# A change to a kernel

A Trainium2 kernel in raw Bass. Each change is traced through the code before it is run; then its result is given, and at the end why.

## The kernel

This version passes the check below. Parts that the changes do not touch are left out, as marked.

~~~python
from contextlib import ExitStack
import concourse.bass as bass
from concourse import mybir
F32 = mybir.dt.float32
F32R = mybir.dt.float32r
F16 = mybir.dt.float16
ALU = mybir.AluOpType
ACT = mybir.ActivationFunctionType
AX = mybir.AxisListType
P = 128
BATCH, SEQ, D = 8, 128, 512
KC = D // P
# ... lines 13 to 18 left out
QT_OPS = 5
# ... lines 20 to 44 left out
class AttentionSems:
    def __init__(self, sem, normed):
# ... lines 47 to 53 left out
        else:
            self.qcp_done, self.qt_done, self.qthi_done, self.qlo_done = (
                sem(n) for n in ("qcp_done", "qt_done", "qthi_done", "qlo_done"))
# ... lines 57 to 83 left out
        self.olo_done = sem("olo_done")
# ... lines 85 to 108 left out
def kv_tile(L, g, b):
    two, three = later(L, g, b, 2), later(L, g, b, 3)
    return three if three is not None and three[0] is L0 else two if two is not None and two[0] is L1 else None
# ... lines 112 to 126 left out
def q_low_written(g, b):
    if first_group(g, b):
        return b + 1
    return g * (NT // 2 * QT_OPS) + (NT - NT // 2 * QT_OPS + (b // 2 + 1) * QT_OPS)
# ... lines 131 to 142 left out
def beside(L, g, b):
    norm = lora = second = None
    if is_at(L, g, L0, 0) and b + EARLY + 2 < NT:
        norm = (0, b + EARLY + 2)
    if is_at(L, g, L0, L0.groups - 1) or is_at(L, g, L1, 0):
        n = b if L is L0 else NT + b
        norm, lora, second = ((1, n - 2) if 0 <= n - 2 < NT else None,
# ... lines 150 to 153 left out
    return norm, lora, second
def scales_ahead(L, g, b):
    return is_at(L, g, L0, L0.groups - 1) and b == NT - 4
def build(nc, a):
    with ExitStack() as ctx:
# ... lines 159 to 282 left out
        bank = [ctx.enter_context(nc.psum_tensor(f"bank{i}", [P, 512], F32)) for i in range(8)]
# ... lines 284 to 309 left out
        lora_rsum, lora_prob, lora_scaled, lora_turned = (
            sem(f"lora_{n}") for n in ("rsum", "prob", "scaled", "turned"))
# ... lines 312 to 319 left out
        def load_context(eng, t):
            src = a["ctx_t"].rearrange("(k p) n -> p k n", p=P)
            eng.dma_start(context_slot(t), src[:, :, t * P:(t + 1) * P]).then_inc(in_ctx[t % CS], 16)
# ... lines 323 to 355 left out
        def qT_moves(L):
            rest = P - L.hd
            first, last = chunks(bank[6][:, :], 2), bank[3][:, 0:2 * P]
            heads = [(slice(0, L.hd), slice(0, 2), first[0:L.hd].rearrange("p c (s q) -> p c s q", s=2)),
                     (slice(0, L.hd), slice(2, 3), last[0:L.hd].rearrange("p (c s q) -> p c s q", c=1, s=2))]
            for c, src in enumerate((first[L.hd:P, 0, :], first[L.hd:P, 1, :], last[L.hd:P, :])):
                heads.append((slice(rest * c, rest * (c + 1)), slice(L.oc, NH),
                              src.rearrange("p (c s q) -> p c s q", c=1, s=2)))
            return heads
# ... lines 365 to 372 left out
        def wait_prior(eng, L, g, b, pick, per):
            if not starts(g, b):
                eng.wait_ge(pick(attn[L.name]), count(g, b, per, 0))
            elif L is L1:
                eng.wait_ge(pick(attn[L0.name]), L0.tiles * per)
# ... lines 378 to 387 left out
        def _(sp):
# ... lines 389 to 407 left out
            for n, name in enumerate(("q_norm_w", "k_norm_w")):
                sp.dma_start((q_weight, k_weight)[n], a[name].partition_broadcast(P)).then_inc(in_small, 16)
            sp.dma_start(xt[:, EARLY:NB, :], x_src[:, EARLY:NB, :]).then_inc(in_x_rest, 16)
            for n, name in enumerate(("g_xattn", "g_ffn")):
# ... lines 412 to 460 left out
        def _(pe):
# ... lines 462 to 471 left out
            def tile_of(src, k, t):
                return at(src, slice(None), k, slice(t * P, (t + 1) * P))
# ... lines 474 to 476 left out
            def norm_turn(n, t):
                pe.wait_ge(norm[n].xn, t + 1)
                if n == 0 and t >= 2:
                    pe.wait_ge(norm[0].lo, 1 if t == 2 else t)
                if n == 3 and t >= 1 and t != NT - 2:
                    pe.wait_ge(norm[3].lo, t)
                b = bank[norm_bank(n, t)]
                for k in range(KC):
                    last = pe.transpose(b[:, k * P:(k + 1) * P], xn[xn_slot(n, t)][:, k * P:(k + 1) * P], ident[:, :])
                last.then_inc(norm[n].turned, 1)
            def kv_proj(L, g, b, sources=(0, 1)):
# ... lines 488 to 499 left out
                for i in sources:
                    src = (cT, xT)[i]
# ... lines 502 to 506 left out
                    for k in range(KC):
                        if tile == 0 and i == 0 and k % 2 == 0:
                            pe.wait_ge(s.wkv_lo, gb * 2 + (k // 2 + 1))
                        last = mm3(out, tile_of(src, k, tile), cols(wkv, k, L.kvw), start=k == 0, stop=k == KC - 1)
# ... lines 511 to 537 left out
            def q_turned(L, g, b, half):
                s = attn[L.name]
                gb, tile = g + b // NT, b % NT
                if half == 0:
                    pe.wait_ge(s.qlo_done, q_low_written(*earlier(L, g, b)[1:]))
# ... lines 543 to 571 left out
            def scores(L, g, b):
# ... lines 573 to 576 left out
                else:
                    pe.wait_ge(s.klo_done, count(g, b, 1, 1))
                    pe.wait_ge(s.qlo_done, q_low_written(g, b))
# ... lines 580 to 586 left out
            def values(L, g, b, second=None):
                s = attn[L.name]
                if second is not None:
                    pe.wait_ge(norm[2].lo, second + 1)
                for i in range(2):
                    pe.wait_ge(s.cast_done[i], count(g, b, 2, 2))
                if not starts(g, b):
                    pe.wait_ge(s.olo_done, count(g, b, L.op, 0))
                elif L is L1:
                    pe.wait_ge(attn[L0.name].olo_done, L0.tiles)
# ... lines 597 to 601 left out
            def project(L, g, b, beside_norm=None):
                s = attn[L.name]
                gb, tile = g + b // NT, b % NT
                pe.wait_ge(s.olo_done, count(g, b, L.op, L.op))
                if beside_norm is not None and norm_bank(*beside_norm) == 5:
                    pe.wait_ge(norm[beside_norm[0]].lo, beside_norm[1] + 1)
                if not starts(g, b):
                    pe.wait_ge(s.yadd_done, count(g, b, 1, 0))
                elif L is L1:
                    pe.wait_ge(attn[L0.name].yadd_done, L0.tiles)
                for c in range(L.oc):
                    if tile == 0:
                        pe.wait_ge(s.wo_lo, gb * L.oc + (c + 1))
                    last = mm3(bank[5][:, :], at(oT, slice(None), c, slice(None)),
                               at(wo, slice(None), c, slice(None)), start=c == 0, stop=c == L.oc - 1)
                last.then_inc(s.y_done, 1)
            def lora_project(t):
                pe.wait_ge(norm[1].lo, t + 1)
                if t >= 1:
                    pe.wait_ge(lora_added, t)
                pe.wait_ge(lw_lo, 2)
                for k in range(KC):
                    last = mm3(bank[2][:, 0:LW], tile_of(xT, k, t), at(lw, slice(None), k, slice(None)),
                               start=k == 0, stop=k == KC - 1)
                last.then_inc(lora_proj, 1)
            def lora_turn(t):
                pe.wait_ge(lora_scaled, t + 1)
                pe.transpose(bank[2][:, 0:P], lora_act[t % 2], ident[:, :]
                             ).then_inc(lora_turned, 1)
            def lora_project_out(t):
                pe.wait_ge(lora_lo, t + 1)
                mm3(bank[2][:, :], at(tT, slice(None), 0, slice(None)),
                    at(lb, slice(None), 0, slice(None)), start=True, stop=True).then_inc(lora_out, 1)
            def step(L, g, b):
                beside_norm, lora, second = beside(L, g, b)
                one, two, three, prev = (later(L, g, b, n) for n in (1, 2, 3, -1))
                kv = kv_tile(L, g, b)
                if kv is not None:
                    kv_proj(*kv)
                if lora is not None:
# ... lines 642 to 654 stand in the diff
                    q_turned(*two, 1)
                elif three is not None:
# ... lines 657 to 664 stand in the diff
                if two is not None and two[0] is L1 and three is None:
                    k_turn(*two)
# ... lines 667 to 675 stand in the diff
            awake(22)
            norm_turn(0, 0)
            norm_turn(0, 1)
            awake(10)
            q_proj(L0, 0, 0)
            kv_proj(L0, 0, 0)
            q_proj(L0, 0, 1)
            kv_proj(L0, 0, 1)
            norm_turn(0, 2)
            kv_proj(L0, 0, 2, (0,))
            scores(L0, 0, 0)
            kv_proj(L0, 0, 2, (1,))
            norm_turn(0, 3)
            q_proj(L0, 0, 2)
            def gate_up(n):
                half, m = divmod(n, MT)
                toks = slice(half * HALF, (half + 1) * HALF)
                if m < MS:
                    pe.wait_ge(ff_cast, 2 * m + 2)
                else:
                    pe.wait_ge(in_ff[2 if m < ML else 3], 48 if m < ML else 64)
                if n < 3:
                    if n > 0:
                        pe.wait_ge(ff_hidden, n)
                    banks = (bank[6], bank[7])
                else:
                    pe.wait_ge(ff_hidden, max(n - 1, 3))
                    banks = (bank[4 + n % 2], bank[6 + n % 2])
                if n == 3:
                    pe.wait_ge(attn[L1.name].yadd_done, L1.tiles)
                if n == 4:
                    pe.wait_ge(norm[3].lo, NT)
                for w, out, done in ((ff_w(0, m), banks[0], ff_gate), (ff_w(1, m), banks[1], ff_up)):
                    for k in range(KC):
                        for i, x_part in enumerate(xT):
                            last = pe.matmul(out[:, :], w[:, k, :], x_part[:, k, toks],
                                             start=k == 0 and i == 0, stop=k == KC - 1 and i == 1)
                    last.then_inc(done, 1)
            def down(n):
# ... lines 715 to 717 left out
                for i, ready in enumerate((ff_hi, ff_lo)):
# ... lines 719 to 736 left out
            norm_turn(3, NT - 4)
# ... lines 738 to 741 left out
            norm_turn(3, NT - 3)
# ... lines 743 to 748 left out
            norm_turn(3, NT - 2)
            gate_up(3)
            norm_turn(3, NT - 1)
# ... lines 752 to 757 left out
        def _(act):
            def copy(out, in_):
                return act.activation(out, in_, ACT.Copy)
            def norm_hi(n, t):
                act.wait_ge(norm[n].turned, t + 1)
                copy(xT[0][:, :, t * P:(t + 1) * P], chunks(bank[norm_bank(n, t)][:, :], KC)
                     ).then_inc(norm[n].hi, 1)
# ... lines 765 to 809 left out
            def qt_evac(L, g, b):
                s = attn[L.name]
                act.wait_ge(s.qt_done, count(g, b, 1, 1))
                copy(flat(qT[b % 2][0])[0:L.hd, :], bank[6][0:L.hd, :]).then_inc(s.qthi_done, 1)
            def qt_two_evac(L, g, b):
                s = attn[L.name]
                act.wait_ge(s.q_done, q_projected(g, b))
                for rows, heads, src in qT_moves(L):
                    copy(qT_two[rows, 0, heads], src).then_inc(s.qthi_done, 1)
# ... lines 819 to 833 left out
            def o_evac(L, g, b):
# ... lines 835 to 837 left out
                for rows, cs, prows, pcols in head_moves(L):
                    copy(oT[0][rows, cs, :], chunks(bank[4][prows, pcols], cs.stop - cs.start)
# ... lines 840 to 845 left out
            def q_hi(L, g, k):
                s = attn[L.name]
                act.wait_ge(s.in_q, g * 32 + 32)
                for out, in_ in zip(q_block(L, g, wq[0], k), raw_q_block(L, g, k)):
# ... lines 850 to 858 left out
            def lora_act_hi(t):
                act.wait_ge(lora_turned, t + 1)
                copy(tT[0][:, 0, :], bank[2][:, 0:P]).then_inc(lora_hi, 1)
# ... lines 862 to 866 left out
            def step(L, g, b):
                beside_norm, lora, second = beside(L, g, b)
                one, two, three = (later(L, g, b, n) for n in (1, 2, 3))
                kv = kv_tile(L, g, b)
                new_kv, new_q = new_weights(L, g, b)
                new_o = b == 1
                if b == 0 and is_at(L, g, L0, L0.groups - 1):
                    s = attn[L0.name]
                    act.wait_ge(s.wq_lo, L0.groups)
                    act.wait_ge(s.wq_lo_rest, L0.groups * 3)
                    act.dma_start(chunks(raw_q[:, 0:KC * LW], KC),
                                  a["lora_w"].rearrange("(k p) n -> p k n", p=P)).then_inc(in_lora, 16)
                    act.dma_start(raw_q[:, KC * LW:KC * LW + D], a["lora_b"]).then_inc(in_lora, 16)
                if new_o and L is L1:
                    wait_prior(act, L, g, 0, lambda s: s.y_done, 1)
                    o_hi(L, g, 0)
                if new_o:
                    o_hi(L, g, 1)
                if is_at(L, g, L0, L0.groups - 1) and b == 1:
                    lora_weight_hi()
                if kv is not None:
                    kv_evac(*kv)
                load_next(L, g, b)
                if lora is not None:
                    router_exp(lora)
                if new_kv is not None:
                    kv_hi(*new_kv, 0)
                if new_o and L is L0:
                    o_hi(L, g, 2)
                if new_o and is_at(L, g, L0, 0):
                    o_hi(L, g, 3)
                if new_o and L is L1:
                    o_hi(L, g, 2)
                if second is not None and lora is None:
                    norm_hi(2, second)
                if beside_norm is not None and beside_norm[0] == 0:
# ... lines 903 to 918 stand in the diff
                    probs_high(*one, 0)
                if three is not None and three[0] is L0:
                    if one is not None:
                        probs_high(*one, 1)
                    if new_o and not is_at(L, g, L0, 0):
                        o_hi(L, g, 3)
# ... lines 925 to 930 stand in the diff
                        q_hi(*new_q, 1)
                else:
                    if three is not None and by_rows(*three):
                        q_evac(*three)
                    if three is not None and two is not None and two[0] is L1:
# ... lines 936 to 943 stand in the diff
                if three is not None and three[0] is L0:
                    q_high(*three)
                if three is not None and three[0] is L1 and not by_rows(*three) and three[2] % 2:
                    qt_two_evac(*two)
                if new_q is not None and L is L1:
                    q_hi(*new_q, 3)
                    q_hi(*new_q, 0)
                    q_hi(*new_q, 1)
                    q_hi(*new_q, 2)
# ... lines 953 to 959 stand in the diff
                    q_hi(*new_q, 3)
            gate_src, up_src = (a[n].rearrange("(k p) n -> p k n", p=P) for n in ("gate_t", "up_t"))
            def load_staged(b):
                s = attn[L1.name]
                if b == 1:
                    act.wait_ge(s.wq_lo, q_blocks(L1, L1.groups - 1, 1, 1))
                    act.wait_ge(s.wq_lo_rest, q_blocks(L1, L1.groups - 1, 3, 3))
                    act.dma_start(staged[0][0], gate_src[:, :, 0:4 * P]).then_inc(in_ff[0], 16)
                if b == 2:
                    act.dma_start(staged[0][1], up_src[:, :, 0:4 * P]).then_inc(in_ff[0], 16)
                if b == 3:
                    act.wait_ge(s.wkv_lo, L1.groups * 2)
                    act.dma_start(staged[1][0], gate_src[:, :, 4 * P:6 * P]).then_inc(in_ff[0], 16)
                    act.dma_start(staged[1][1], up_src[:, :, 4 * P:6 * P]).then_inc(in_ff[0], 16)
                if b == 4:
                    act.wait_ge(s.wo_lo, L1.groups * L1.oc)
                    act.dma_start(staged[2][0], gate_src[:, :, 6 * P:MS * P]).then_inc(in_ff[0], 16)
                    act.dma_start(staged[2][1], up_src[:, :, 6 * P:MS * P]).then_inc(in_ff[0], 16)
            def load_next(L, g, b):
                s = attn[L.name]
                if not isinstance(g, int) or g < L.groups - 1:
                    nl, ng = L, g + 1
                elif L is L0:
                    nl, ng = L1, 0
                else:
                    load_staged(b)
                    return
                if b == 3 and nl is not L:
                    act.wait_ge(lw_lo, 2)
                    load_q(act, nl, ng, 0)
                if b == 3 or b == 2 and nl is L:
                    act.wait_ge(s.wq_lo, q_blocks(L, g, 1, 1))
                    act.wait_ge(s.wq_lo_rest, q_blocks(L, g, 3, 3))
                    load_q(act, nl, ng, b - 2)
                if b == 2:
                    if raw_kv_at(nl, ng) is not raw_kv:
# ... lines 996 to 1010 left out
            norm_hi(0, 0)
# ... lines 1012 to 1016 left out
            norm_hi(0, 1)
# ... lines 1018 to 1027 left out
            norm_hi(0, 2)
# ... lines 1029 to 1034 left out
            norm_hi(0, 3)
# ... lines 1036 to 1057 left out
            norm_hi(3, NT - 4)
# ... lines 1059 to 1061 left out
            norm_hi(3, NT - 3)
# ... lines 1063 to 1066 left out
            norm_hi(3, NT - 2)
            sigmoid(3)
            norm_hi(3, NT - 1)
# ... lines 1070 to 1074 left out
        def _(dve):
            def low(out, in_, hi):
                return dve.tensor_tensor(out, in_, hi.bitcast(F32), ALU.subtract)
            def norm_stats(n, t):
                if n == 0:
                    dve.wait_ge(in_x if t < EARLY else in_x_rest, 16 if t < NB else 32)
                elif n == 1:
                    dve.wait_ge(attn[L0.name].yadd_done, L0.tiles - NT + t + 1)
                elif n == 2:
                    dve.wait_ge(lora_added, t + 1)
                else:
                    dve.wait_ge(attn[L1.name].yadd_done, L1.tiles - NT + t + 1)
                dve.bn_stats(stats[:, 6 * t:6 * t + 6], xt[:, t, :]).then_inc(norm[n].stats, 1)
                dve.wait_ge(norm[n].stats, t + 1)
                dve.bn_aggr(moments[:, 2 * t:2 * t + 2], stats[:, 6 * t:6 * t + 6]).then_inc(norm[n].moments, 1)
            def norm_scale(n, t):
                dve.wait_ge(norm[n].rstd, t + 1)
                if n in (1, 2) and t >= 1:
                    dve.wait_ge(norm[n].turned, t)
                if n in (0, 3) and t >= 2:
                    dve.wait_ge(norm[n].turned, t - 1)
                dve.tensor_scalar(xn[xn_slot(n, t)], xt[:, t, :], moments[:, 2 * t:2 * t + 1], rstd[:, t:t + 1],
                                  ALU.subtract, ALU.mult).then_inc(norm[n].xn, 1)
            def norm_low(n, t):
                sl = slice(t * P, (t + 1) * P)
                dve.wait_ge(norm[n].hi, t + 1)
                low(xT[1][:, :, sl], chunks(bank[norm_bank(n, t)][:, :], KC), xT[0][:, :, sl]
                    ).then_inc(norm[n].lo, 1)
            def context_low(t):
                sl = slice(t * P, (t + 1) * P)
                dve.wait_ge(ctx_hi, t + 1)
                low(cT[1][:, :, sl], context_slot(t), cT[0][:, :, sl]).then_inc(ctx_lo, 1)
            def kv_low(L, g, b):
                s, hd = attn[L.name], L.hd
                dve.wait_ge(s.vhi_done, count(g, b, 1, 1))
                ps = kv_bank(L, g, b)
                vhi, vlo = v_parts(L, b)
                low(vlo, chunks(ps[:, 0:2 * L.kvw], 2)[:, :, hd:L.kvw], vhi).then_inc(s.vlo_done, 1)
                if L.normed:
                    dve.wait_ge(s.kr_done, count(g, b, 1, 1))
                for i in range(2):
                    out, k_rows = kn[:, i * hd:(i + 1) * hd], ps[:, i * L.kvw:i * L.kvw + hd]
                    if L.normed:
                        dve.scalar_tensor_tensor(out, k_rows, kr[:, 2 * (b % 2) + i:2 * (b % 2) + i + 1], k_weight,
                                                 ALU.mult, ALU.mult).then_inc(s.kn_done, 1)
                    else:
                        dve.tensor_scalar(out, k_rows, float(hd) ** -0.5, None, ALU.mult).then_inc(s.kn_done, 1)
            def k_low(L, g, b):
                s = attn[L.name]
                if L.normed:
                    dve.wait_ge(s.ka_done, count(g, b, 1, 1))
                    dve.tensor_tensor(k_piece[:, 1, :], kn, k_piece[:, 0, :], ALU.subtract).then_inc(s.kb_done, 1)
                else:
                    dve.wait_ge(s.khi_done, count(g, b, 1, 1))
                    hi, lo = (w[0:L.hd, 0, :] for w in kT[b % 2])
                    low(lo, bank[7][0:L.hd, 0:KV], hi).then_inc(s.klo_done, 1)
            def qt_low(L, g, b):
                s = attn[L.name]
                dve.wait_ge(s.qthi_done, count(g, b, 1, 1))
                low(flat(qT[b % 2][1])[0:L.hd, :], bank[6][0:L.hd, :], flat(qT[b % 2][0])[0:L.hd, :]
# ... lines 1135 to 1142 stand in the diff
                dve.wait_ge(s.qa_done, count(g, b, NH, NH))
                for h in range(NH):
                    r = NH * (b % 2) + h
                    dve.scalar_tensor_tensor(q_piece[:, 1, h, :], q_bank(L, g, b)[:, h * P:(h + 1) * P], rq[:, r:r + 1],
                                             q_piece[:, 0, h, :], ALU.mult, ALU.subtract).then_inc(s.qb_done, 1)
            def row_max(L, g, b, i):
                s = attn[L.name]
                dve.wait_ge(s.s_done, count(g, b, 2, i + 1))
                pr = slice(2 * i, 2 * i + 2)
                if L.normed:
                    dve.tensor_reduce(mx[:, pr], chunks(bank[i][:, :], 2), AX.X, ALU.max, negate=True
                                      ).then_inc(s.mx_done, 1)
                    dve.wait_ge(s.mx_done, count(g, b, 2, i + 1))
                    dve.tensor_scalar(nb[:, pr], mx[:, pr], w_max[:, 2:3], None, ALU.mult).then_inc(s.nb_done, 1)
                else:
                    dve.tensor_reduce(nb[:, pr], chunks(bank[i][:, :], 2), AX.X, ALU.max, negate=True
                                      ).then_inc(s.nb_done, 1)
            def rows_inverse(L, g, b, i):
                s = attn[L.name]
                pr = slice(2 * i, 2 * i + 2)
                dve.wait_ge(s.exp_done, count(g, b, NH, 2 * i + 2))
                dve.tensor_scalar(sums_in[:, pr], sums[:, pr], 1.0 / PSCALE, None, ALU.mult).then_inc(s.sc_done, 1)
                dve.wait_ge(s.sc_done, count(g, b, 2, i + 1))
                dve.reciprocal(rs[:, pr], sums_in[:, pr]).then_inc(s.rs_done, 1)
            def probs_low(L, g, b, i):
                s = attn[L.name]
                dve.wait_ge(s.rs_done, count(g, b, 2, i + 1))
                for h in range(2):
                    n = 2 * i + h
                    dve.wait_ge(s.pa_done, count(g, b, NH, n + 1))
                    dve.scalar_tensor_tensor(piece[:, i, 1, h, :], probs[:, n, :], rs[:, n:n + 1],
                                             piece[:, i, 0, h, :], ALU.mult, ALU.subtract).then_inc(s.pb_done, 1)
            def o_low(L, g, b):
                s = attn[L.name]
                for rows, cs, prows, pcols in head_moves(L):
                    dve.wait_ge(s.ohi_done, count(g, b, L.op, L.op))
                    low(oT[1][rows, cs, :], chunks(bank[4][prows, pcols], cs.stop - cs.start),
                        oT[0][rows, cs, :]).then_inc(s.olo_done, 1)
# ... lines 1181 to 1198 left out
                dve.tensor_tensor(lora_act[t % 2].rearrange("p (h r) -> p h r", h=EXPERTS),
                                  bank[2][:, 0:P].rearrange("p (h r) -> p h r", h=EXPERTS),
                                  l8.rearrange("p (h r) -> p h r", r=1).to_broadcast([P, EXPERTS, RANK]),
                                  ALU.mult).then_inc(lora_scaled, 1)
            def lora_low(t):
                dve.wait_ge(lora_hi, t + 1)
                low(tT[1][:, 0, :], bank[2][:, 0:P], tT[0][:, 0, :]).then_inc(lora_lo, 1)
            def lora_add(t):
                dve.wait_ge(lora_out, t + 1)
                dve.scalar_tensor_tensor(xt[:, t, :], bank[2][:, :], tg_lora[:, 0:1], xt[:, t, :],
                                         ALU.mult, ALU.add).then_inc(lora_added, 1)
            def kv_lo(L, g, i):
                s = attn[L.name]
                sl = slice(i * 2 * L.kvw, (i + 1) * 2 * L.kvw)
                dve.wait_ge(s.wkv_hi, g * 2 + (i + 1))
                low(flat(wkv[1])[:, sl], raw_kv_at(L, g)[:, sl], flat(wkv[0])[:, sl]).then_inc(s.wkv_lo, 1)
            def o_lo(L, g, c):
                s = attn[L.name]
                dve.wait_ge(s.wo_hi, g * L.oc + (c + 1))
                low(wo[1][:, c, :], rawo(L)[:, c, :], wo[0][:, c, :]).then_inc(s.wo_lo, 1)
            def q_lo(L, g, k):
                s = attn[L.name]
                dve.wait_ge(s.wq_hi, q_blocks(L, g, KC, q_block_place(L, g, k)))
                for out, in_, hi in zip(q_block(L, g, wq[1], k), raw_q_block(L, g, k), q_block(L, g, wq[0], k)):
                    low(out, in_, hi).then_inc(s.wq_lo_rest, 1)
            def step(L, g, b):
                beside_norm, lora, second = beside(L, g, b)
                one, two, three, prev = (later(L, g, b, n) for n in (1, 2, 3, -1))
                prior = earlier(L, g, b) or (L, g, b)
                kv = kv_tile(L, g, b)
                next_norm, _, next_second = beside(*one)
                ahead, scaled = scales_ahead(L, g, b), scales_ahead(*prior)
                new_kv, new_q = new_weights(L, g, b)
                new_kv = new_kv if new_kv is not None and new_kv[0] is L0 else None
                new_o = L is L0 and b == 1
                if new_o:
# ... lines 1235 to 1244 stand in the diff
                    norm_scale(*beside_norm)
                if one is not None and not (L is L0 and starts(g, b)):
                    row_max(*one, 0)
                    row_max(*one, 1)
                if lora is not None:
                    lora_scale(lora)
                if new_o:
                    o_lo(L, g, 2)
                if new_o and is_at(L, g, L0, 0):
                    o_lo(L, g, 3)
                if new_kv is not None:
# ... lines 1256 to 1265 stand in the diff
                    rows_inverse(*one, 0)
                if kv is not None and kv[0] is L0:
# ... lines 1268 to 1275 stand in the diff
                    probs_low(*one, 0)
                if three is not None and kv is not None and kv[0] is L1:
                    k_low(*kv)
                if one is not None:
                    probs_low(*one, 1)
                if three is None and kv is not None:
                    k_low(*kv)
                if new_o and not is_at(L, g, L0, 0):
                    o_lo(L, g, 3)
                if new_kv is not None:
# ... lines 1286 to 1296 stand in the diff
                if prev is not None:
                    y_add(*prev)
                if new_q is not None and L is L1:
# ... lines 1300 to 1313 stand in the diff
                    q_low(*three)
                if ahead:
                    q_lo(*new_q, 0)
                if three is not None and by_rows(*three):
# ... lines 1318 to 1326 stand in the diff
            s = attn[L0.name]
            norm_stats(0, 0)
            norm_stats(0, 1)
            norm_scale(0, 0)
            norm_scale(0, 1)
            q_lo(L0, 0, 0)
            norm_low(0, 0)
            q_lo(L0, 0, 1)
            q_lo(L0, 0, 2)
            kv_lo(L0, 0, 0)
            context_low(0)
            kv_lo(L0, 0, 1)
            norm_low(0, 1)
            dve.wait_ge(in_small, 80)
            dve.tensor_tensor(k_weight, q_weight, k_weight, ALU.mult).then_inc(scalars, 1)
            dve.wait_ge(scalars, 1)
            dve.scalar_tensor_tensor(q_weight, k_weight, -1.0, k_weight, ALU.mult, ALU.max).then_inc(scalars, 1)
            dve.wait_ge(scalars, 2)
            dve.tensor_reduce(w_max[:, 0:1], q_weight, AX.X, ALU.max).then_inc(scalars, 1)
            dve.wait_ge(scalars, 3)
            dve.tensor_scalar(w_max[:, 0:1], w_max[:, 0:1], 1e-30, None, ALU.max).then_inc(scalars, 1)
            dve.wait_ge(scalars, 4)
            dve.reciprocal(w_max[:, 1:2], w_max[:, 0:1]).then_inc(scalars, 1)
            dve.tensor_scalar(w_max[:, 2:3], w_max[:, 0:1], float(L0.hd) ** 0.5 / QSCALE / QSCALE, None, ALU.mult
                              ).then_inc(scalars, 1)
            dve.wait_ge(scalars, 6)
            dve.tensor_scalar(k_weight, k_weight, w_max[:, 1:2], QSCALE, ALU.mult, ALU.mult).then_inc(scalars, 1)
            dve.wait_ge(scalars, 7)
            context_low(1)
            norm_stats(0, 2)
            q_low(L0, 0, 0)
            kv_low(L0, 0, 0)
            norm_scale(0, 2)
            k_low(L0, 0, 0)
            norm_stats(0, 3)
            context_low(2)
            q_low(L0, 0, 1)
            norm_low(0, 2)
# ... lines 1365 to 1368 left out
            norm_scale(0, 3)
# ... lines 1370 to 1376 left out
            norm_low(0, 3)
            probs_low(L0, 0, 0, 1)
            norm_stats(0, EARLY + 2)
            context_low(EARLY + 2)
            norm_scale(0, EARLY + 2)
# ... lines 1382 to 1406 left out
            norm_scale(3, NT - 4)
# ... lines 1408 to 1416 left out
            norm_stats(3, NT - 3)
            norm_low(3, NT - 4)
            hidden_lo(0)
            o_low(L1, g, NT - 2)
            norm_scale(3, NT - 3)
            gated(1)
            hide(1)
            norm_low(3, NT - 3)
            hidden_lo(1)
            y_add(L1, g, NT - 2)
            norm_stats(3, NT - 2)
            o_low(L1, g, NT - 1)
            norm_scale(3, NT - 2)
# ... lines 1430 to 1433 left out
            norm_stats(3, NT - 1)
            norm_low(3, NT - 2)
            norm_scale(3, NT - 1)
            gated(3)
            hide(3)
            norm_low(3, NT - 1)
# ... lines 1440 to 1450 left out
        def _(pool):
            def norm_rstd(n, t):
                pool.wait_ge(norm[n].moments, t + 1)
                pool.tensor_scalar(var_e[:, t:t + 1], moments[:, 2 * t + 1:2 * t + 2], LN_EPS, None, ALU.add
                                   ).then_inc(norm[n].vareps, 1)
                pool.wait_ge(norm[n].vareps, t + 1)
                pool.tensor_tensor(rstd[:, t:t + 1], var_e[:, t:t + 1], half_neg[:, 0:1], ALU.pow
                                   ).then_inc(norm[n].rstd, 1)
# ... lines 1459 to 1465 left out
            def q_lo(L, g, k):
                s = attn[L.name]
                pool.wait_ge(s.wq_hi, q_blocks(L, g, KC, q_block_place(L, g, k)))
                for out, in_, hi in zip(q_block(L, g, wq[1], k), raw_q_block(L, g, k), q_block(L, g, wq[0], k)):
# ... lines 1470 to 1489 left out
                s = attn[L.name]
                c = slice(NH * (b % 2), NH * (b % 2) + NH)
                pool.wait_ge(s.qsq_done, count(g, b, NH, NH))
                pool.tensor_scalar(qvar[:, c], qsum[:, c], QSCALE ** -2, RMS_EPS * L0.hd * QSCALE ** -2, ALU.mult,
                                   ALU.add).then_inc(s.qvar_done, 1)
                pool.wait_ge(s.qvar_done, count(g, b, 1, 1))
                pool.tensor_tensor(rq[:, c], qvar[:, c], half_neg[:, 0:NH], ALU.pow).then_inc(s.rq_done, 1)
            def cast_q(L, g, b):
                s = attn[L.name]
                n = g * NT + b
                pool.wait_ge(s.qturned, 16 * (n + 1))
                if n >= 2:
                    pool.wait_ge(s.s_done, 2 * (n - 1))
                for c in range(2):
                    pool.tensor_copy(qT[n % 2][c], q_turned[:, c * NH:(c + 1) * NH, :]).then_inc(s.qcast_done, 1)
            def cast_k(L, g, b):
                s = attn[L.name]
                n = g * NT + b
                pool.wait_ge(s.kturned, 16 * (n + 1))
                if n >= 2:
                    pool.wait_ge(s.s_done, 2 * (n - 1))
                for c in range(2):
                    pool.tensor_copy(kT[n % 2][c][:, 0, :], k_turned[:, 2 * c:2 * c + 2, :].rearrange("p n q -> p (n q)")
                                     ).then_inc(s.kcast_done, 1)
            def lora_weight_lo():
                for i, (at, w, n) in enumerate(((0, lw, KC * LW), (KC * LW, lb, D))):
                    pool.wait_ge(lw_hi, i + 1)
                    part_low(flat(w[1]), raw_q[:, at:at + n], flat(w[0])).then_inc(lw_lo, 1)
            def step(L, g, b):
                beside_norm, lora, second = beside(L, g, b)
                one, two, three = (later(L, g, b, n) for n in (1, 2, 3))
                prior = earlier(L, g, b) or (L, g, b)
                kv = kv_tile(L, g, b)
                new_kv, new_q = new_weights(L, g, b)
                new_kv = new_kv if new_kv is not None and new_kv[0] is L1 else None
                new_o = L is L1 and b == 1
# ... lines 1526 to 1538 stand in the diff
                    cast_k(*two)
                    cast_q(*two)
                load_down_first(L, g, b)
                if is_at(L, g, L1, L1.groups - 1) and b == NT - 3:
                    pool.wait_ge(in_ff[0], 96)
                    pool.wait_ge(attn[L1.name].kv_done, L1.tiles)
                    for m in range(4):
                        cast_ff(m)
                if new_kv is not None:
                    kv_lo(*new_kv, 0)
                    kv_lo(*new_kv, 1)
                if new_o:
                    for c in range(early_o, L.oc):
                        o_lo(L, g, c)
                if is_at(L, g, L0, L0.groups - 1) and b == 2:
                    lora_weight_lo()
                if three is not None and three[0] is L0:
                    q_norm(*three)
# ... lines 1557 to 1563 stand in the diff
                    q_lo(*new_q, 3)
# ... lines 1565 to 1571 stand in the diff
            def load_down_first(L, g, b):
                if is_at(L, g, L1, 1) and b in (3, 4):
                    pool.wait_ge(lora_added, NT)
                    m = slice(2 * (b - 3), 2 * (b - 3) + 2)
                    pool.dma_start(down_first[:, m, :], down_src[:, m, :]).then_inc(in_ff[1], 16)
            def cast_ff(m):
                group, at = ((0, m) if m < 4 else (1, m - 4) if m < 6 else (2, m - 6))
                for which in range(2):
                    pool.tensor_copy(ff_chunk[m][which], staged[group][which][:, :, at * P:(at + 1) * P]
                                     ).then_inc(ff_cast, 1)
            down_src = a["down_t"].rearrange("(m p) n -> p m n", p=P)
            pool.memset(ident[:, :], 0.0).then_inc(consts, 1)
            pool.memset(half_neg[:, :], -0.5).then_inc(consts, 1)
            pool.memset(hd_eps[:, :], RMS_EPS * L0.hd).then_inc(consts, 1)
            pool.wait_ge(consts, 3)
            pool.affine_select(out=ident[:, :], in_=ident[:, :], compare_op=ALU.not_equal, fill=1.0, base=0,
                               pattern=[[-1, P]], channel_multiplier=1).then_inc(consts, 1)
            pool.wait_ge(consts, 4)
            norm_rstd(0, 0)
            norm_rstd(0, 1)
            q_lo(L0, 0, 3)
            q_norm(L0, 0, 0)
            k_norm(L0, 0, 0)
            norm_rstd(0, 2)
            q_norm(L0, 0, 1)
            cast_q(L0, 0, 0)
            cast_k(L0, 0, 0)
            norm_rstd(0, 3)
            k_norm(L0, 0, 1)
            cast_q(L0, 0, 1)
            cast_k(L0, 0, 1)
            norm_rstd(0, EARLY + 2)
            k_norm(L0, 0, 2)
            q_norm(L0, 0, 2)
            cast_probs(L0, 0, 0, 0)
            for L in (L0, L1):
                for g in range(L.groups):
# ... lines 1609 to 1614 left out
            norm_rstd(3, NT - 3)
# ... lines 1616 to 1623 left out
            norm_rstd(3, NT - 2)
            norm_rstd(3, NT - 1)
# ... lines 1626 to 1665 left out
~~~

## The check

Each version is built for the chip and then run in the instruction-level simulator with its race detector on. The run must end, and the outputs must be finite and agree with the reference within bounds. A version can fail by a data race, a semaphore race, a deadlock, NaN or inf, wrong values, a read of memory that it has not written, or a refusal by the build. The simulator fills memory that was never written with NaN and refuses most reads of bytes that still belong to an earlier tile.

## Change 1, to the kernel above

~~~diff
--- before.py
+++ after.py
@@ -642,13 +642,13 @@
                     lora_project(lora)
                 if one is not None:
                     scores(*one)
-                if second is not None:
-                    wait_prior(pe, L, g, b, lambda s: s.olo_done, prev[0].op)
-                    norm_turn(2, second)
                 if beside_norm is not None and beside_norm[0] <= 1:
                     if beside_norm[0] == 1:
                         wait_prior(pe, *prev, lambda s: s.yadd_done, 1)
                     norm_turn(*beside_norm)
+                if second is not None:
+                    wait_prior(pe, L, g, b, lambda s: s.olo_done, prev[0].op)
+                    norm_turn(2, second)
                 if three is not None and (three[0] is L0 or by_rows(*three)):
                     q_proj(*three)
                 elif three is not None and three[2] % 2:
@@ -657,8 +657,6 @@
                     q_turned(*three, 0)
                 if two is not None and two[0] is L1 and three is not None:
                     k_turn(*two)
-                if lora is not None:
-                    lora_turn(lora)
                 if starts(g, b) and L is L0:
                     pe.wait_ge(attn[L.name].qb_done, 3 * NH)
                 values(L, g, b, second)
@@ -667,9 +665,11 @@
                 if beside_norm is not None and beside_norm[0] > 1:
                     norm_turn(*beside_norm)
                 if lora is not None:
-                    lora_project_out(lora)
+                    lora_turn(lora)
                 if prev is not None:
                     project(*prev, beside_norm)
+                if lora is not None:
+                    lora_project_out(lora)
                 if three is not None and by_rows(*three):
                     q_turn(*three)
             pe.wait_ge(consts, 4)
@@ -903,16 +903,14 @@
                     norm_hi(*beside_norm)
                 if one is not None:
                     exps(*one, 0)
+                if beside_norm is not None and beside_norm[0] == 1:
+                    norm_hi(*beside_norm)
                 if second is not None and lora is not None:
                     norm_hi(2, second)
-                if beside_norm is not None and beside_norm[0] == 1:
-                    norm_hi(*beside_norm)
                 if new_kv is not None and new_kv[0] is L1:
                     kv_hi(*new_kv, 1)
                 if one is not None:
                     exps(*one, 1)
-                if lora is not None:
-                    lora_act_hi(lora)
                 if is_at(L, g, L0, 0) and b + EARLY + 3 < NT:
                     context_hi(b + EARLY + 3)
                 if one is not None:
@@ -925,6 +923,8 @@
                     if new_kv is not None:
                         kv_hi(*new_kv, 1)
                     k_high(*kv)
+                    if lora is not None:
+                        lora_act_hi(lora)
                     q_squares(*three)
                     if new_q is not None:
                         q_hi(*new_q, 0)
@@ -936,8 +936,12 @@
                         k_evac(*two)
                     if one is not None:
                         probs_high(*one, 1)
+                    if lora is not None:
+                        lora_act_hi(lora)
                     if three is None and two is not None:
                         k_evac(*two)
+                if beside_norm is not None and beside_norm[0] > 1 and three is None:
+                    norm_hi(*beside_norm)
                 if L is L0 and b == 0:
                     wait_prior(act, L, g, 0, lambda s: s.y_done, 1)
                     o_hi(L, g, 0)
@@ -953,7 +957,7 @@
                 if three is not None and by_rows(*three):
                     qt_evac(*three)
                 o_evac(L, g, b)
-                if beside_norm is not None and beside_norm[0] > 1:
+                if beside_norm is not None and beside_norm[0] > 1 and three is not None:
                     norm_hi(*beside_norm)
                 if new_q is not None and L is L0:
                     q_hi(*new_q, 2)
@@ -1135,8 +1139,8 @@
                     ).then_inc(s.qlo_done, 1)
             def qt_two_low(L, g, b):
                 s = attn[L.name]
-                dve.wait_ge(s.qthi_done, q_low_written(g, b))
-                for rows, heads, src in qT_moves(L):
+                for n, (rows, heads, src) in enumerate(qT_moves(L)):
+                    dve.wait_ge(s.qthi_done, q_low_written(g, b) - (QT_OPS - 1 - n))
                     low(qT_two[rows, 1, heads], src, qT_two[rows, 0, heads]).then_inc(s.qlo_done, 1)
             def q_low(L, g, b):
                 s = attn[L.name]
@@ -1235,10 +1239,10 @@
                     o_lo(L, g, 1)
                 if lora is not None:
                     router_logits(lora)
+                if beside_norm is not None and beside_norm[0] == 1 and not scaled:
+                    norm_scale(*beside_norm)
                 if second is not None and not scaled:
                     norm_scale(2, second)
-                if beside_norm is not None and beside_norm[0] == 1 and not scaled:
-                    norm_scale(*beside_norm)
                 if kv is not None and kv[0] is L1:
                     kv_low(*kv)
                 if beside_norm is not None and beside_norm[0] > 1 and three is None:
@@ -1256,10 +1260,10 @@
                     kv_lo(*new_kv, 0)
                 if beside_norm is not None and beside_norm[0] > 1 and three is not None:
                     norm_scale(*beside_norm)
+                if beside_norm is not None and beside_norm[0] <= 1:
+                    norm_low(*beside_norm)
                 if second is not None:
                     norm_low(2, second)
-                if beside_norm is not None and beside_norm[0] <= 1:
-                    norm_low(*beside_norm)
                 if next_norm is not None and next_norm[0] == 0:
                     norm_stats(*next_norm)
                 if one is not None:
@@ -1268,8 +1272,6 @@
                     kv_low(*kv)
                 if one is not None:
                     rows_inverse(*one, 1)
-                if lora is not None:
-                    lora_low(lora)
                 if is_at(L, g, L0, 0) and b + EARLY + 3 < NT:
                     context_low(b + EARLY + 3)
                 if one is not None:
@@ -1286,11 +1288,10 @@
                     kv_lo(*new_kv, 1)
                 if kv is not None and kv[0] is L0:
                     k_low(*kv)
+                if lora is not None:
+                    lora_low(lora)
                 if three is not None and three[0] is L1 and not by_rows(*three) and three[2] % 2:
                     qt_two_low(*two)
-                if lora is not None:
-                    lora_add(lora)
-                    norm_stats(2, lora)
                 if new_q is not None and L is L1:
                     q_lo(*new_q, 0)
                     q_lo(*new_q, 1)
@@ -1300,14 +1301,17 @@
                     q_lo(*new_q, 2)
                 if next_norm is not None and next_norm[0] > 0:
                     norm_stats(*next_norm)
+                if lora is not None:
+                    lora_add(lora)
+                    norm_stats(2, lora)
                 if next_norm is not None and next_norm[0] == 0:
                     norm_scale(*next_norm)
                 if L is L0 and b == 0:
                     o_lo(L, g, 0)
                 if ahead:
                     o_low(L, g, b)
+                    norm_scale(*next_norm)
                     norm_scale(2, next_second)
-                    norm_scale(*next_norm)
                 if new_q is not None and L is L0 and not ahead:
                     q_lo(*new_q, 0)
                 if three is not None and three[0] is L0:
@@ -1318,9 +1322,11 @@
                     qt_low(*three)
                 if new_q is not None and L is L0:
                     q_lo(*new_q, 1)
+                if beside_norm is not None and beside_norm[0] > 1 and three is None:
+                    norm_low(*beside_norm)
                 if not ahead:
                     o_low(L, g, b)
-                if beside_norm is not None and beside_norm[0] > 1:
+                if beside_norm is not None and beside_norm[0] > 1 and three is not None:
                     norm_low(*beside_norm)
                 if new_q is not None and L is L0:
                     q_lo(*new_q, 2)
@@ -1526,13 +1532,15 @@
                 early_o = 2 if new_o and not is_at(L, g, L1, 0) else 0
                 next_norm, _, next_second = beside(*one)
                 ahead = scales_ahead(L, g, b)
+                if beside_norm is not None and beside_norm[0] == 1 and not scales_ahead(*prior):
+                    norm_rstd(*beside_norm)
                 if second is not None and not scales_ahead(*prior):
                     norm_rstd(2, second)
-                if beside_norm is not None and beside_norm[0] > 0 and not scales_ahead(*prior):
-                    norm_rstd(*beside_norm)
                 for c in range(early_o):
                     o_lo(L, g, c)
                 cast_probs(L, g, b, 1)
+                if beside_norm is not None and beside_norm[0] == 3:
+                    norm_rstd(*beside_norm)
                 if kv is not None and kv[0] is L0:
                     k_norm(*kv)
                 if two is not None and two[0] is L0:
@@ -1557,7 +1565,7 @@
                 if next_norm is not None and next_norm[0] == 0:
                     norm_rstd(*next_norm)
                 if ahead:
-                    norm_rstd(2, next_second)
+                    norm_rstd(*next_norm)
                 if one is not None and is_at(L, g, L1, L1.groups - 1) and b == NT - 3:
                     norm_rstd(3, NT - 4)
                 if new_q is not None and L is L1:
@@ -1565,7 +1573,7 @@
                 if one is not None:
                     cast_probs(*one, 0)
                 if ahead:
-                    norm_rstd(*next_norm)
+                    norm_rstd(2, next_second)
                 if new_q is not None and L is L0:
                     q_lo(*new_q, 3)
             gate_src, up_src = (a[n].rearrange("(k p) n -> p k n", p=P) for n in ("gate_t", "up_t"))
~~~

### Trace

**Step 1. Hunks in order.**
- PE 642: `norm_turn(1)` now precedes `norm_turn(2)`.
- PE 657/667: `lora_turn` moves after `values`, and `lora_project_out` after `project`; both touch bank 2.
- ACT 903: `norm_hi(1)` precedes `norm_hi(2)`. `lora_act_hi` moves into both later branches.
- ACT 936/953: `norm_hi(3)` moves before `o_evac` when `three is None`.
- DVE 1135: `qt_two_low` waits on `qthi_done` per piece; banks 6 and 3, buffer `qT_two`.
- DVE 1235/1256: norm 1 precedes norm 2 for scale and low.
- DVE 1268–1300: `lora_low` moves after `k_low`, and `lora_add` plus `norm_stats(2)` after `norm_stats(next_norm)`.
- DVE 1307/1318: the ahead scales are swapped, and `norm_low(3)` precedes `o_low` when `three is None`.
- Pool 1526–1565: `norm_rstd` order changes; norm 3 goes after `cast_probs`, and the ahead pair is swapped.

**Step 2. Norm 1 before norm 2 on PE.** `norm_turn(1)` waits for `yadd_done` before `prev`. That add belongs to the previous DVE step, because `y_add(*prev)` runs one step late. `norm_turn(2)` waits for the earlier `olo_done`, also from a previous step. ACT, DVE and Pool take the same new order: rstd 1 then 2, scale 1 then 2, turn, hi and low likewise. No engine in this chain wants norm 2 first. `values` waits for `norm[2].lo` at `second + 1`, and `norm_low(2, second)` stands in the same DVE step before `rows_inverse`. Closed.

**Step 3. Ahead step, b = NT - 4.** Pool runs `norm_rstd(*next_norm)`, then `cast_probs(*one, 0)`, then `norm_rstd(2, next_second)`. DVE produces the moments of next_norm first, then runs `lora_add` and `norm_stats(2, lora)`, then the two scales as 1, 2. Can Pool's first wait close a circle? The moments need `y_add(prev)`, which needs `project`, which follows `values`. `values` needs `cast_probs(L, g, b, 1)`, which is earlier on Pool. No circle. In the next step the `not scaled` guards skip both scales, and Pool's `not scales_ahead(*prior)` skips both rstds. Each is issued once.

**Step 4. The lora chain.** PE runs `values`, `lora_turn`, `project(prev)`, `lora_project_out`. ACT reaches `lora_act_hi` after `k_high(*kv)` or after `probs_high(*one, 1)`. It needs `lora_turned`, hence `values`, hence `cast_done` from Pool and `norm[2].lo` from DVE. In the L0 branch Pool's `q_norm(*three)` needs the later `q_squares`, but `cast_probs(L, g, b, 1)` precedes it. DVE's `k_low(*kv)` needs ACT's `k_high`, which stands before `lora_act_hi`. `lora_low` then precedes `y_add(prev)`, and `project(prev)` does not wait on it. `lora_project_out` waits on `lora_lo`, and `lora_add` on `lora_out`. All edges point forward.

**Step 5. Bank 2 and xT.** `lora_turn` waits `lora_scaled`, DVE's read of bank 2. `lora_project_out` waits `lora_lo`, after both readers of the turned block. The next `lora_project(t)` waits `lora_added` at t. The selections in `kv_bank` and `q_bank` are left out. `norm_stats(2, t)` still waits `lora_added`, so norm 2 overwrites tile t of xT only after `lora_project(t)`. No fault is visible.

**Step 6. Does `lora_add` now sit behind a blocked wait?** Before it come `q_lo(*new_q, ...)` for L1. Those wait on ACT's `q_hi`, which follows `lora_act_hi` and needs nothing of `lora_add`. `norm_stats(*next_norm)` waits on the yadd just issued. Fine.

**Step 7. Norm 3 with three None.** DVE scales early and now waits for a Pool rstd placed after `cast_probs(L, g, b, 1)`. That cast uses `probs_low(*one, 1)` of the previous DVE step. PE turns norm 3 after `values`, ACT takes hi before `o_evac`, and DVE takes low before `o_low`. `values` needs neither `o_evac` nor `o_low` of its own tile, and `project(prev)` needs the previous tile's. No cycle on the printed lines.

**Step 8. `qt_two_low` counts.** `qT_moves` gives two pieces plus three, which equals `QT_OPS = 5`. With 8 tiles, g = 1, b = 0 gives 20 + (8 - 20 + 5) = 13. The waits are 9, 10, 11, 12, 13. The first-group evacuations end at 8, so piece n waits for exactly ACT's piece n. ACT is strict FIFO and increments on completion, so `qT_two[rows, 0, heads]` is written before DVE reads it. The SBUF data is ordered, and the values are right.

**Step 9. What else did the old single wait order?** It kept DVE off banks 6 and 3 until ACT had read all five pieces. Three remainders fill one head's rows, so 3(128 - hd) = hd and hd = 96. The pieces are:
- 0: bank 6, partitions 0–95.
- 1: bank 3, partitions 0–95.
- 2: bank 6, partitions 96–127, chunk 0.
- 3: bank 6, partitions 96–127, chunk 1.
- 4: bank 3, partitions 96–127.

DVE piece 0 against ACT piece 2 shares bank 6 in different quadrants, which the PSUM page of the Trainium skill allows. DVE piece 2 waits for 11 and reads bank 6, partitions 96–127. ACT piece 3 produces count 12 from the same bank and quadrant. Nothing orders that pair: ACT does not wait for DVE, and DVE does not wait for 12. The same page counts ScalarE and VectorE reads of one bank and quadrant as a collision, disjoint columns included.

**Step 10. Can they meet in time?** By the VectorE page's cycle table, the 512-, 256-, 256- and 256-column ACT reads take about 570, 357, 357 and 357 ns. ACT piece 3 then spans about 1284–1641 ns. DVE starts near 570 and spends about 658 + 392 ns on pieces 0 and 1, so piece 2 starts near 1620. The overlap is narrow by timing, but the unordered pair is certain.

**Step 11. Neighbouring code.** `q_low` waits `count(g, b, NH, NH)` before any head of its PSUM bank, and `o_low` waits for all `L.op` copies of bank 4. `probs_low`, over SBUF, waits piecewise. The printed kernel therefore orders whole-bank reads elsewhere, and this hunk drops that ordering.

**Step 12. Weighing.** The reorderings trace without a cycle and the counts agree. The exposed place is `wait_ge(s.qthi_done, q_low_written(g, b) - (QT_OPS - 1 - n))`, which lets VectorE and ScalarE read bank 6, quadrant 3 together. A PSUM bank conflict is forecast. The main doubt is whether two reads are reported when no write is involved; if not, the version passes.

Verdict before the run: it fails with a data race (chance of passing: 45 in 100).

### Result

The version failed with a data race.

~~~text
PsumBankConflict: PSUM bank conflict (core 0): DVE READ(bank6) and the earlier Activation READ(bank6) both use PSUM bank 6, partitions 96-127, and nothing orders them: the earlier instruction is Activation instruction #1667 and engine DVE is only synchronized with Activation instructions through #1666.
Prior Instruction I-7861 : ACT Activation out=[dt.float32r@split_set+1223040:[[37376, 32], [1024, 2], [1, 128]]] in=[dt.float32@bank6_set+49408:[[512, 32], [1, 256]], 0, 1, 0] func=ActivationFunctionType.Copy  update:S[c_qthi_done]++1
Current Instruction I-10550 : DVE TensorTensor wait:S[c_qthi_done]>=11 out=[dt.float32r@split_set+27520:[[37376, 32], [1024, 2], [1, 128]]] in=[dt.float32@bank6_set+49152:[[512, 32], [1, 256]], dt.float32@split_set+27008:[[37376, 32], [1024, 2], [1, 128]]] op=AluOpType.subtract  update:S[c_qlo_done]++1
~~~

## Trying a fix

Step 9 found it: DVE I-10550, waiting for 11, is piece 2; ACT I-7861, #1667, is piece 3, which brings count 12. DVE must know #1667 before piece 2. Pieces 0, 1, 3 and 4 keep their own counts, as the change intended.

~~~diff
--- before.py
+++ after.py
@@ -1141,5 +1141,5 @@
                 s = attn[L.name]
                 for n, (rows, heads, src) in enumerate(qT_moves(L)):
-                    dve.wait_ge(s.qthi_done, q_low_written(g, b) - (QT_OPS - 1 - n))
+                    dve.wait_ge(s.qthi_done, q_low_written(g, b) - (QT_OPS - 1 - (3 if n == 2 else n)))
                     low(qT_two[rows, 1, heads], src, qT_two[rows, 0, heads]).then_inc(s.qlo_done, 1)
             def q_low(L, g, b):
~~~

For g = 1, b = 0 the waits become 9, 10, 12, 12, 13. Piece 2 then follows both ACT reads of bank 6, partitions 96-127; pieces 0 and 1 meet later ACT reads only in other quadrants. No count exceeds 13, and ACT waits for none of these DVE pieces while making them, so no circle is added. The remaining risk is a hidden fault in the norm 3 reordering, whose steps come later; it traces cleanly, so a pass is likely. Chance of passing: 84 in 100.

The patched version passed the check.

The run confirms that the last fault is gone and that no other was hidden behind it in the simulator; the patched version was not run on a chip. The patch cures the fault by adding one count to one wait. It gives up only the overlap of DVE piece 2 with ACT piece 3. The forecast's waits rest on 8 tiles, which are set in left-out lines. The lora and norm moves passed together, so no run tested any of them alone.

## Why change 1 failed

The rule that decides comes from the PSUM page of the Trainium skill: two engines must be kept apart by bank and quadrant, reads against reads and disjoint columns included. An ordered SBUF operand does not order the PSUM reads beside it. Before the change, the single wait for `q_low_written(g, b)` protected these lines, since DVE touched neither bank until all five copies were done. On a chip, an overlap in time raises `PSUM_COLLISION` and can return wrong data, so the missing order is a real hazard; whether these two reads meet in time is not run.

The trace in hindsight. The forecast was right, and step 9 decided it. The 8 tiles of step 8 and the head width of 96 in step 9 are inferred, since the lines that set them are left out; the printed wait and the 32-partition operands fit both. Step 11 placed `probs` in SBUF without its declaration. The result settles step 12's doubt: two reads with no write are reported. The pass of the patched version, which keeps the reordered lora and norm steps, settles steps 2 to 7 for the simulator, as a group. The near overlap in step 10 is an estimate, not run.

To carry over. When one wait for a whole group of PSUM evacuations is split into per-piece waits, check for each piece that every other engine's access to the same bank and 32-partition quadrant is ordered against it, reads of other columns included, not only that its own SBUF input is written.
